# A change to a kernel

A Trainium2 kernel in raw Bass for eight cores. Each change is traced through the code before it is run; then its result is given, and at the end why.

## The inputs

From the reference program:

~~~python
kernel_name = 'mk_cond_resid_d4_seqx_r8_c6db6d'
~~~

The reference program's inputs, by name, type and shape, before any split over the cores:

~~~text
x: float32 [8, 128, 512]
itok_B_1_7: int32 [8]
itok_Bx16_0_63: int32 [8, 16]
itok_B_207_1644: int32 [8]
itok_B_0_2: int32 [8]
pos_BxS: int32 [8, 128]
itok_B_0_7: int32 [8]
mask_BxS_bf1: bool [8, 128]
L0_cond_weight: float32 [512, 512]
L0_cond_bias: float32 [512]
L0_cond_lora_a_weights: float32 [8, 16, 512]
L0_cond_lora_b_weights: float32 [8, 512, 16]
L0_cond_scaling_factors: float32 [8]
L1_cond_Wq: float32 [4096, 512]
L1_cond_Wk: float32 [1024, 512]
L1_cond_Wv: float32 [1024, 512]
L1_cond_Wo: float32 [512, 4096]
L1_cond_q_norm_w: float32 [128]
L1_cond_k_norm_w: float32 [128]
L1_cond_k_cache: float32 [64, 32, 8, 128]
L1_cond_v_cache: float32 [64, 32, 8, 128]
L2_cond_W: float32 [512, 512]
L2_cond_lora_A: float32 [5, 512, 32]
L2_cond_lora_B_w: float32 [512, 32]
L3_cond_wq: float32 [512, 4096]
L3_cond_wk: float32 [512, 1024]
L3_cond_wv: float32 [512, 1024]
L3_cond_wo: float32 [4096, 512]
L3_cond_aq: float32 [8, 512, 16]
L3_cond_bq: float32 [8, 16, 4096]
L3_cond_ak: float32 [8, 512, 16]
L3_cond_bk: float32 [8, 16, 1024]
L3_cond_av: float32 [8, 512, 16]
L3_cond_bv: float32 [8, 16, 1024]
L3_cond_ao: float32 [8, 4096, 16]
L3_cond_bo: float32 [8, 16, 512]
~~~

## The kernel

This version passes the check below. Parts that the changes do not touch are left out, as marked.

~~~python
from contextlib import ExitStack
import numpy as np
import concourse.bass as bass
from concourse import mybir
F32 = mybir.dt.float32
F32R = mybir.dt.float32r
I32 = mybir.dt.int32
U8 = mybir.dt.uint8
ALU = mybir.AluOpType
ACT = mybir.ActivationFunctionType
NCORES = 8
B, S, DM = 8, 128, 512
P = 128
CH = DM // P
HD = 128
HALF = HD // 2
G, HG = 8, 4
QW = HG * HD
KVW = 2 * HD
PW = QW + KVW
PAGES, PSIZE, NPP = 64, 32, 16
CACHE = NPP * PSIZE
CC = CACHE // P
KEYS = CACHE + S
KH = KEYS // 2
NCH = CC + 1
GPG = 2
ADAPTERS0, ADAPTERS2, ADAPTERS3 = 8, 5, 8
RANK0, RANK2, RANK3 = 16, 32, 16
OW = DM + RANK3
OH = OW // 2
BLOCK = 32
STACK = 3 * BLOCK
B3_PLACED = 16 * 2 * 3
SCALE = 1.0 / float(np.sqrt(HD))
EPS = 1e-6
MASKED1 = 1e30
FMAX = float(np.finfo(np.float32).max)
LORA_SCALING2 = 16 / 32
TWO_PI = 2.0 * float(np.pi)
# ... lines 41 to 43 left out
SIN_MAX = 3.1415925
ROUND = 1.5 * 2.0**23
W0_AT, WQKV1_AT, W2_AT, WQKV3_AT = 0, 1, 1 + G, 2 + G
IN_SLOTS, OUT_GROUPS = 8, 3
FIRST_SPLIT = WQKV1_AT + 2
ROW_A0, ROW_B0, ROW_A2, ROW_A3, ROW_BO3, ROW_KV = range(6)
N_ROWS = ROW_KV + CC * G // GPG
class Pair:
    def __init__(self, hi, lo):
        self.hi, self.lo = hi, lo
    def __getitem__(self, key):
        return Pair(self.hi[key], self.lo[key])
class AttentionSems:
    def __init__(self, sem, layer):
        self.q_done = sem(layer + "_q_done")
        self.kv_done = sem(layer + "_kv_done")
        self.q_sb = sem(layer + "_q_sb")
        self.kv_sb = sem(layer + "_kv_sb")
        self.v_hi = sem(layer + "_v_hi")
        self.v_lo = sem(layer + "_v_lo")
        self.rope_a = sem(layer + "_rope_a")
        self.rope_b = sem(layer + "_rope_b")
        self.roped_done = sem(layer + "_roped_done")
        self.qk_t = sem(layer + "_qk_t")
# ... lines 68 to 96 left out
    def __init__(self, sem, layer):
        super().__init__(sem, layer)
        self.ao_sb = sem(layer + "_ao_sb")
class DenseSems:
    def __init__(self, sem, layer):
        self.a_in = sem(layer + "_a_in")
        self.a_hi = sem(layer + "_a_hi")
        self.a_split = sem(layer + "_a_split")
        self.b_in = sem(layer + "_b_in")
        self.low_done = sem(layer + "_low_done")
        self.low_sb = sem(layer + "_low_sb")
        self.sum_done = sem(layer + "_sum_done")
        self.x_added = sem(layer + "_x_added")
def build(nc, d, out):
    with ExitStack() as ctx:
        def sb(name, shape, dt=F32):
            return ctx.enter_context(nc.sbuf_tensor(name, shape, dt))
        def pair(name, shape):
            return Pair(sb(name + "_hi", shape, F32R), sb(name + "_lo", shape, F32R))
        def ps(name, width=512):
            return ctx.enter_context(nc.psum_tensor(name, [P, width], F32))
        def sem(name):
            return ctx.enter_context(nc.semaphore(name))
# ... lines 120 to 133 left out
        pT = pair("pT", [P, 3, QW])
        qkv = sb("qkv", [P, PW])
        rope_a = sb("rope_a", [P, QW + HD])
        rope_b = sb("rope_b", [P, QW + HD])
        roped = sb("roped", [P, QW + HD])
        cos_q, sin_q, cos_k, sin_k, cos_3, sin_3 = (
            sb(n, [P, 1, HD]) for n in ("cos_q", "sin_q", "cos_k", "sin_k", "cos_3", "sin_3"))
        mask1 = sb("mask1", [P, KEYS])
        mask3 = sb("mask3", [P, S])
# ... lines 143 to 156 left out
        key_i = probs[:, 2, 0:CACHE].bitcast(I32)
        key_f = rope_b[:, 0:CACHE]
        sumsq = sb("sumsq", [P, HG + 1])
        rstd = sb("rstd", [P, 2, HG + 1])
# ... lines 161 to 178 left out
        neg_half = sb("neg_half", [P, HG + 1])
        tp0, tp1, pq, po = ps("tp0"), ps("tp1"), ps("pq"), ps("po")
        sc = [ps("sc0", 1024), ps("sc1", 1024)]
        kcT_ps, qT_ps, kT_ps1, kT_ps3 = (sc[1][:, 512:1024], sc[1][:, 0:QW], sc[0][:, 512:512 + S],
                                         tp1[:, KVW:KVW + S])
        pkv = tp1[:, 0:KVW]
        o_ps1, o_ps3 = pq[:], sc[1][:, 512:1024]
        po2 = sc[0][:, 512:512 + OH]
        pT_ps = [tp0[:], tp1[:], sc[0][:, 0:512], tp0[:], tp1[:]]
# ... lines 188 to 211 left out
        D0, A1, D2, A3 = DenseSems(sem, "d0"), CachedSems(sem, "a1"), DenseSems(sem, "d2"), AdaptedSems(sem, "a3")
        def out_arrived(m, h):
            return w_out_arrived[m % OUT_GROUPS][h], 16 * (m // OUT_GROUPS + 1)
        def in_width(n):
            return DM if n in (W0_AT, W2_AT) else PW
        def in_slot(n, c):
            k = n * CH + c
            return k % IN_SLOTS, 16 * (k // IN_SLOTS + 1)
        def wait_multiplied(eng, n):
            if n in (W0_AT, W2_AT):
                eng.wait_ge((D0 if n == W0_AT else D2).sum_done, 1)
            else:
                A, g = (A1, n - WQKV1_AT) if n < W2_AT else (A3, n - WQKV3_AT)
                eng.wait_ge(A.q_done, g + 1)
                eng.wait_ge(A.kv_done, g + 1)
        def split_count(n):
            return n - FIRST_SPLIT + 1
        def wait_in_free(eng, n):
            if n - 2 >= FIRST_SPLIT:
                wait_multiplied(eng, n - 2)
        def in_hi(eng, copy, n, c):
            slot, arrived = in_slot(n, c)
            wait_in_free(eng, n)
            eng.wait_ge(w_in_arrived[slot], arrived)
            w = in_width(n)
            copy(w_in.hi[:, n % 2, c, 0:w], w_in_st[:, slot, 0:w]).then_inc(w_in_hi[c], 1)
        def in_lo(eng, ops, n, c):
            slot, _ = in_slot(n, c)
            eng.wait_ge(w_in_hi[c], split_count(n))
            w = in_width(n)
            ops.tensor_tensor(w_in.lo[:, n % 2, c, 0:w], w_in_st[:, slot, 0:w],
                              w_in.hi[:, n % 2, c, 0:w].bitcast(F32), ALU.subtract)\
               .then_inc(w_in_split[c], 1)
        def wait_out_free(eng, m, h):
            used = m - OUT_GROUPS
            if used >= 0:
                A, g = (A1, used) if used < G else (A3, used - G)
                eng.wait_ge(A.out_done, HG * g + h + 1)
        def three(outp, left, right, start, stop):
            nc.tensor.matmul(outp, left.hi, right.hi, start=start, stop=False)
            nc.tensor.matmul(outp, left.hi, right.lo, start=False, stop=False)
            return nc.tensor.matmul(outp, left.lo, right.hi, start=False, stop=stop)
        def normalise(ops, first, end):
            p = probs[:, first:end, :]
            r = recip[:, first:end].rearrange("p (h o) -> p h o", o=1).to_broadcast([P, end - first, KEYS])
            return ops.tensor_tensor(p, p, r, ALU.mult)
        def kv_of(g, at, width):
            lo = (g % GPG) * KVW + at
            return kv_st[:, (g // GPG) % 2, :, lo:lo + width]
        def kv_arrived(g):
            return kv_in[(g // GPG) % 2], 16 * CC * (g // GPG // 2 + 1)
        block = ctx.enter_context(nc.Block())
        @block.sync
        def _(sp):
            def load_in(n):
                src = (d["w0"] if n == W0_AT else d["w2"] if n == W2_AT else
                       d["wqkv1"][n - WQKV1_AT] if n < W2_AT else d["wqkv3"][n - WQKV3_AT])
                used = n - IN_SLOTS // CH
                if 0 <= used < FIRST_SPLIT:
                    wait_multiplied(sp, used)
                for c in range(CH):
                    slot, _ = in_slot(n, c)
                    if used >= FIRST_SPLIT:
                        sp.wait_ge(w_in_split[c], split_count(used))
                    sp.dma_start(w_in_st[:, slot, 0:in_width(n)], src[:, c]).then_inc(w_in_arrived[slot], 16)
            def load_out(m):
                src = d["wo1"][m] if m < G else d["wo3"][m - G]
                for h in range(HG):
                    wait_out_free(sp, m, h)
                    sp.dma_start(w_out[:, m % OUT_GROUPS, h, 0:DM], src[:, h]).then_inc(out_arrived(m, h)[0], 16)
            def place_b3(g):
                if g >= 2:
                    sp.wait_ge(A3.q_done, g - 1)
                    sp.wait_ge(A3.kv_done, g - 1)
                for i, part in enumerate((b3_lo, b3_hi, b3_hi)):
                    for below, lo, hi in ((0, 0, QW + HD), (RANK3, QW + HD, PW)):
                        at = i * BLOCK + below
                        sp.dma_start(b3[at:at + RANK3, g % 2, lo:hi].bitcast(F32),
                                     part[g * RANK3:(g + 1) * RANK3, lo:hi]).then_inc(b3_placed[g % 2], 16)
# ... lines 291 to 323 left out
        def _(pe):
            def transposes(outs_ins):
                for o, i in outs_ins:
                    last = nc.tensor.matmul(o, i, ident[:], start=True, stop=True, is_transpose=True)
                return last
            def keep_warm(n):
                transposes([(po[:, 0:P], ident[:])] * n)
            def flip_x(added):
                for half in range(2):
                    if added is not None:
                        pe.wait_ge(added, half + 1)
                    transposes([(flipped[half][:, i], x[:, (2 * half + i) * P:(2 * half + i + 1) * P])
                                for i in range(2)]).then_inc(t_done, 1)
            def low_rank(bank, a, cols, last_of):
                for c in range(CH):
                    last = three(bank, a[:, cols(c)], xT[:, c], c == 0, c == CH - 1)
                last.then_inc(last_of, 1)
            def weigh_whole(bank, n, lo, hi, stop, flips=None, between=None):
                for c in range(CH):
                    slot, arrived = in_slot(n, c)
                    if flips is not None:
                        pe.wait_ge(t_f, 2 * flips - 1 + c // 2)
                    pe.wait_ge(w_in_arrived[slot], arrived)
                    last = nc.tensor.matmul(bank, xT_f[:, c], w_in_st[:, slot, lo:hi], start=(c == 0),
                                            stop=stop and c == CH - 1)
                    if c == CH - 2 and between is not None:
                        between()
                return last
            def weigh(bank, n, lo, hi, stop, flips=None, between=None):
                for c in range(CH):
# ... lines 354 to 363 left out
                for c in range(CH):
                    last = nc.tensor.matmul(bank, xT.lo[:, c], w_in.hi[:, n % 2, c, lo:hi],
                                            start=False, stop=stop and c == CH - 1)
                return last
            def dense0():
                def low_ranks():
                    pe.wait_ge(D0.a_in, 16)
                    for c in range(CH):
                        last = nc.tensor.matmul(tp1[0:RANK0, 0:S], a0[:, c * RANK0:(c + 1) * RANK0], xT_f[:, c],
                                                start=(c == 0), stop=(c == CH - 1))
                    last.then_inc(D0.low_done, 1)
# ... lines 375 to 384 left out
            def dense2():
                def low_ranks():
                    pe.wait_ge(D2.a_split, 1)
                    low_rank(tp1[0:RANK2, 0:S], a2, lambda c: slice(c * RANK2, (c + 1) * RANK2), D2.low_done)
                weigh(dense_ps, W2_AT, 0, DM, False, 3, low_ranks)
                pe.wait_ge(D2.b_in, 16)
                pe.wait_ge(D2.low_sb, 1)
                nc.tensor.matmul(dense_ps, low[0:RANK2], b_dense[0:RANK2, 0:DM], start=False, stop=True)\
                    .then_inc(D2.sum_done, 1)
                flip_x(D2.x_added)
                keep_warm(5)
            def attention(A, cached):
                first_in, first_out = (WQKV1_AT, 0) if cached else (WQKV3_AT, G)
                o_ps, kT_ps = (o_ps1, kT_ps1) if cached else (o_ps3, kT_ps3)
                def flip_cached(g):
                    pe.wait_ge(*kv_arrived(g))
                    k = kv_of(g, 0, HD)
                    transposes([(kcT_ps[:, c * P:(c + 1) * P], k[:, c]) for c in range(CC)])\
                        .then_inc(A.kc_t, 1)
                def project_kv(g):
                    n = first_in + g
                    if n < FIRST_SPLIT:
                        if g == 0:
                            pe.wait_ge(t_f, 4)
                        last = weigh_whole(pkv, n, QW, PW, True)
                    else:
                        last = weigh(pkv, n, QW, PW, cached)
                    if not cached:
                        if g == 0:
                            pe.wait_ge(low3_hi, 5)
                            pe.wait_ge(low3_lo, 2)
                        pe.wait_ge(b3_placed[g % 2], B3_PLACED * (g // 2 + 1))
                        last = nc.tensor.matmul(pkv, low3[:, 1], b3[:, g % 2, QW:PW], start=False, stop=True)
                    last.then_inc(A.kv_done, 1)
                def project_q(g):
                    if cached and g >= 2:
                        pe.wait_ge(A.o_sb, g - 1)
                    n = first_in + g
                    if n < FIRST_SPLIT:
                        last = weigh_whole(pq[:], n, 0, QW, True)
                    else:
                        last = weigh(pq[:], n, 0, QW, cached, 4 if n == WQKV3_AT else None,
                                     low_ranks3 if n == WQKV3_AT else None)
                    if not cached:
                        if g == 0:
                            pe.wait_ge(low3_hi, 3)
                            pe.wait_ge(low3_lo, 1)
                        pe.wait_ge(b3_placed[g % 2], B3_PLACED * (g // 2 + 1))
                        last = nc.tensor.matmul(pq[:], low3[:, 0], b3[:, g % 2, 0:QW], start=False, stop=True)
                    last.then_inc(A.q_done, 1)
                def low_ranks3():
                    pe.wait_ge(a3_split, 2)
                    for c in range(CH):
                        last = three(low3_ps, a3[:, c], xT[:, c], c == 0, c == CH - 1)
                    last.then_inc(low3_done, 1)
                def flip_q(g):
                    pe.wait_ge(A.roped_done, 2 if cached and g == 0 else 2 * g + 1)
                    transposes([(qT_ps[:, h * P:(h + 1) * P], roped[:, h * HD:(h + 1) * HD])
                                for h in range(HG)]).then_inc(A.qk_t, 1)
                def flip_k(g):
                    pe.wait_ge(A.roped_done, 2 * g + 2)
                    if not cached:
                        pe.wait_ge(A.v_hi, g + 1)
                    transposes([(kT_ps, roped[:, QW:QW + HD])]).then_inc(A.qk_t, 1)
                def scores(g, heads):
                    for h in heads:
                        q = qT[:, h * HD:(h + 1) * HD]
                        if cached:
                            if h >= 2:
                                pe.wait_ge(A.masked, HG * g + h - 1)
                            for i, (ql, kr) in enumerate(((q.hi, kT.hi), (q.hi, kT.lo), (q.lo, kT.hi))):
                                for t in range(2):
                                    last = nc.tensor.matmul(sc[h % 2][:, 512 * t:512 * t + KH], ql,
                                                            kr[:, t * KH:(t + 1) * KH],
                                                            start=(i == 0), stop=(i == 2))
                            last.then_inc(A.score_done, 1)
                        else:
                            last = nc.tensor.matmul(sc[0][:, h * S:(h + 1) * S], qT3[:, h * HD:(h + 1) * HD],
                                                    kT3[:], start=True, stop=True)
                    if not cached:
                        last.then_inc(A.score_done, 1)
                def project_out(g, heads):
                    banks = ((po[:], 0, DM),) if cached else ((po[:, 0:OH], 0, OH), (po2, OH, OW))
                    m = first_out + g
                    pe.wait_ge(A.o_sb, g + 1)
                    if not cached:
                        pe.wait_ge(A.ao_sb, g + 1)
                    for h in heads:
                        pe.wait_ge(*out_arrived(m, h))
                        for bank, lo, hi in banks:
                            last = nc.tensor.matmul(bank, oT[:, h * HD:(h + 1) * HD], w_out[:, m % OUT_GROUPS, h, lo:hi],
                                                    start=(g == 0 and h == 0), stop=(g == G - 1 and h == HG - 1))
                        last.then_inc(A.out_done, 1)
                def flip_p(g, c):
                    if c >= 3:
                        pe.wait_ge(A.p_lo, NCH * g + c - 2)
                    transposes([(pT_ps[c][:, h * P:(h + 1) * P], probs[:, h, c * P:(c + 1) * P])
                                for h in range(HG)]).then_inc(A.p_t, 1)
                def times_v(g, c, chunks):
                    if c == 0:
                        if cached:
                            pe.wait_ge(A.q_sb, min(g + 2, G))
                            pe.wait_ge(A.vc_lo, g + 1)
                        pe.wait_ge(A.v_lo, g + 1)
                    pe.wait_ge(A.p_lo, chunks * g + c + 1)
                    three(o_ps, v[:, g % 2, c if cached else CC], pT[:, c % 3], c == 0, c == chunks - 1)\
                        .then_inc(A.pv_done, 1)
                def step1(g):
                    last = g == G - 1
                    if g == 1:
                        pe.wait_ge(x1_hi, 1)
                        pe.wait_ge(x1_lo, 1)
                    pe.wait_ge(A.qk_lo, 2 * g + 2)
                    pe.wait_ge(A.kc_lo, g + 1)
                    scores(g, [0, 1])
                    if not last:
                        project_kv(g + 1)
                    scores(g, [2, 3])
                    if not last:
                        project_q(g + 1)
                        pe.wait_ge(A.masked, HG * g + HG)
                        flip_cached(g + 1)
                    if g >= 1:
                        project_out(g - 1, [0, 1, 2])
                    pe.wait_ge(A.scaled, 2 * g + (1 if last else 2))
                    if last:
                        pe.wait_ge(A.pool_scaled, 1)
                    pe.wait_ge(A.norm_done, g + 1)
                    flip_p(g, 0)
                    if not last:
                        pe.wait_ge(A.kv_sb, g + 2)
                        pe.wait_ge(A.v_hi, g + 2)
                    flip_p(g, 1)
                    if g >= 1:
                        project_out(g - 1, [3])
                    flip_p(g, 2)
                    times_v(g, 0, NCH)
                    flip_p(g, 3)
                    times_v(g, 1, NCH)
                    flip_p(g, 4)
                    if not last:
                        flip_q(g + 1)
                    times_v(g, 2, NCH)
                    if not last:
                        flip_k(g + 1)
                    times_v(g, 3, NCH)
                    times_v(g, 4, NCH)
                def step3(g):
                    last = g == G - 1
                    pe.wait_ge(A.qk_hi, 2 * g + 2)
                    scores(g, range(HG))
                    if not last:
                        project_q(g + 1)
                    if g == 0:
                        pe.wait_ge(A.norm_done, g + 1)
                        flip_p(g, 0)
                    if not last:
                        project_kv(g + 1)
                    if g >= 1:
                        project_out(g - 1, [0, 1])
                    if g > 0:
                        pe.wait_ge(A.norm_done, g + 1)
                        flip_p(g, 0)
                    if not last:
                        flip_q(g + 1)
                        if g > 0:
                            flip_k(g + 1)
                    if g > 0:
                        project_out(g - 1, [2, 3])
                    times_v(g, 0, 1)
                    if g == 0:
                        flip_k(g + 1)
                if cached:
                    project_kv(0)
                    flip_cached(0)
                    project_q(0)
                    keep_warm(16)
                else:
                    project_q(0)
                    project_kv(0)
                    keep_warm(6)
                flip_q(0)
                flip_k(0)
                keep_warm(12)
                for g in range(G):
                    (step1 if cached else step3)(g)
                project_out(G - 1, range(HG))
            pe.wait_ge(ident_made, 2)
            keep_warm(14)
            pe.wait_ge(x_in, 16)
            flip_x(None)
            keep_warm(12)
            dense0()
# ... lines 578 to 586 left out
            for half in range(2):
                at = slice(half * DM // 2, (half + 1) * DM // 2)
                nc.tensor.matmul((tp1, pq)[half][:, 0:DM // 2], o_lowT, b_dense[0:RANK3, at], start=True, stop=True)\
                    .then_inc(final_sum, 1)
        @block.scalar
        def _(act):
            def copy(o, i, **kw):
                return nc.scalar.activation(o, i, ACT.Copy, **kw)
            def flip_whole(n):
                for half in range(2):
                    act.wait_ge(t_done, 2 * n - 1 + half)
                    copy(xT_f[:, 2 * half:2 * half + 2], flipped[half]).then_inc(t_f, 1)
            def flip_hi(n):
                for half in range(2):
                    act.wait_ge(t_done, 2 * n - 1 + half)
                    copy(xT.hi[:, 2 * half:2 * half + 2], flipped[half]).then_inc(t_hi, 1)
            def low_of(D, rank, scale):
                act.wait_ge(D.low_done, 1)
                act.wait_ge(half_made, 1)
                copy(low[0:rank], tp1[0:rank, 0:S], scale=scale).then_inc(D.low_sb, 1)
            def take_kv(A, g):
                if g >= 1:
                    act.wait_ge(A.v_lo, g)
                act.wait_ge(A.kv_done, g + 1)
                copy(qkv[:, QW:PW], pkv).then_inc(A.kv_sb, 1)
                copy(v.hi[:, g % 2, CC, :], pkv[:, HD:KVW]).then_inc(A.v_hi, 1)
            def take_q(A, g):
                act.wait_ge(A.q_done, g + 1)
                copy(qkv[:, 0:QW], pq[:]).then_inc(A.q_sb, 1)
            def keys_hi(g):
                act.wait_ge(A1.kc_t, g + 1)
                copy(kT.hi[:, 0:CACHE], kcT_ps).then_inc(A1.kc_hi, 1)
            def values_hi(g):
                act.wait_ge(*kv_arrived(g))
                copy(v.hi[:, g % 2, 0:CC, :], kv_of(g, HD, HD)).then_inc(A1.vc_hi, 1)
            def take_flipped_q(A, g, q):
                act.wait_ge(A.qk_t, 2 * g + 1)
                copy(q, qT_ps).then_inc(A.qk_hi, 1)
            def take_flipped_k(A, g, k, kT_ps):
                act.wait_ge(A.qk_t, 2 * g + 2)
                copy(k, kT_ps).then_inc(A.qk_hi, 1)
            def exp(A, g, h, width):
                act.wait_ge(A.masked, HG * g + h + 1)
                p = probs[:, h, 0:width]
                nc.scalar.activation(p, p, ACT.Exp, bias=neg_max[:, h:h + 1], scale=-1.0,
                                     accum_out=denom[:, h:h + 1]).then_inc(A.exp_done, 1)
            def p_hi(A, g, c, chunks):
                act.wait_ge(A.p_t, chunks * g + c + 1)
                copy(pT.hi[:, c % 3, :], pT_ps[c]).then_inc(A.p_hi, 1)
            def scale_heads(g, heads):
                for h in heads:
                    if h % 2 == 0:
                        act.wait_ge(A1.recip_done, 2 * g + h // 2 + 1)
                    copy(probs[:, h, :], probs[:, h, :], scale=recip[:, h:h + 1]).then_inc(A1.scaled, 1)
            def step1(g):
                last = g == G - 1
# ... lines 643 to 681 left out
            def split_b3():
                act.wait_ge(b3_in, 16)
                copy(b3_all.hi, b3_st).then_inc(b3_hi_made, 1)
# ... lines 685 to 748 left out
            take_flipped_k(A3, 0, kT3[:], kT_ps3)
            for c in range(2):
                in_hi(act, copy, WQKV3_AT + 2, c)
            for g in range(G):
                step3(g)
            act.wait_ge(final_t, 1)
            copy(o_lowT, tp0[0:RANK3, 0:S]).then_inc(final_sb, 1)
        @block.vector
        def _(dve):
            vec = nc.vector
            count = [0]
            def link(ins):
                count[0] += 1
                ins.then_inc(dve_step, 1)
                dve.wait_ge(dve_step, count[0])
            def lo_part(dst, src, hi_sem, value, lo_sem):
                dve.wait_ge(hi_sem, value)
                vec.tensor_tensor(dst.lo, src, dst.hi.bitcast(F32), ALU.subtract).then_inc(lo_sem, 1)
            def flip_lo(n):
                for half in range(2):
                    lo_part(xT[:, 2 * half:2 * half + 2], flipped[half], t_hi, 2 * (n - 2) - 1 + half, t_lo)
            def split_a(D, st, dst):
                dve.wait_ge(D.a_in, 16)
                vec.tensor_copy(dst.hi[:], st[:]).then_inc(D.a_hi, 1)
                lo_part(dst[:], st[:], D.a_hi, 1, D.a_split)
            def add_to_x(bank, added):
                for half in range(2):
                    at = slice(half * DM // 2, (half + 1) * DM // 2)
                    vec.tensor_tensor(x[:, at], x[:, at], bank[:, at], ALU.add).then_inc(added, 1)
            def add_sum(D):
                dve.wait_ge(D.sum_done, 1)
                add_to_x(dense_ps, D.x_added)
            def row_numbers():
                dve.wait_ge(small_in, 16)
                link(vec.tensor_copy(small_f[:], small[:]))
                dve.wait_ge(fixed_in, 16)
                r = small_f[:, 0:N_ROWS]
                link(vec.tensor_tensor(r, r, fixed[:, 0:N_ROWS], ALU.mult))
                link(vec.tensor_tensor(r, r, fixed[:, N_ROWS:2 * N_ROWS], ALU.add))
                vec.tensor_copy(rows[:], r).then_inc(rows_made, 1)
            def turns_of_angles():
                length, at = small_f[:, N_ROWS:N_ROWS + 1], small_f[:, N_ROWS + 1:N_ROWS + 2]
                vec.tensor_copy(pos[:, 1:2], at)
                link(vec.tensor_tensor(pos[:, 0:1], length, fixed[:, 2 * N_ROWS:2 * N_ROWS + 1], ALU.add))
                dve.wait_ge(const_in, 16)
                for layer in range(2):
                    ins = vec.tensor_scalar(ang[:, layer * HALF:(layer + 1) * HALF], freqs[:, layer],
                                            pos[:, layer:layer + 1], None, ALU.mult)
                link(ins)
                for k in range(2):
                    ins = vec.tensor_scalar(turns[:, k], ang, 1.0 / TWO_PI, 0.25 * k, ALU.mult, ALU.add)
                link(ins)
                link(vec.tensor_scalar(turns, turns, ROUND, -ROUND, ALU.add, ALU.add))
            def less_turns(i):
                link(vec.tensor_scalar(part, turns, (PI_1, PI_2, PI_3)[i], None, ALU.mult))
                both = ang.rearrange("p (o e) -> p o e", o=1).to_broadcast([P, 2, 2 * HALF])
                link(vec.tensor_tensor(args, both if i == 0 else args, part, ALU.subtract))
            def sine_arguments():
                link(vec.tensor_scalar(args[:, 1], args[:, 1], TWO_PI / 4, None, ALU.add))
                vec.tensor_scalar(args, args, SIN_MAX, -SIN_MAX, ALU.min, ALU.max).then_inc(args_made, 1)
            def tables():
                dve.wait_ge(sines_made, 1)
                dve.wait_ge(norms_made, 1)
                cos1 = sines[:, 1, 0]
                for t_cos, k in ((cos_q, 0), (cos_k, 1)):
                    vec.tensor_tensor(t_cos[:, 0, 0:HALF], cos1, norm_w[:, 2 * k], ALU.mult)
                    ins = vec.tensor_tensor(t_cos[:, 0, HALF:HD], cos1, norm_w[:, 2 * k + 1], ALU.mult)
                ins.then_inc(cosines_made, 1)
            def norm_weights():
                dve.wait_ge(norms_in, 16)
                link(vec.tensor_scalar(norm_w[:, 0:2], norm_w[:, 0:2], -SCALE, None, ALU.mult))
                vec.tensor_scalar(norm_n[:], norm_w[:].rearrange("p (t u) e -> p t u e", u=2)[:, :, 1, :],
                                  -1.0, None, ALU.mult).then_inc(norms_made, 1)
            def key_numbers():
                dve.wait_ge(keys_made, 1)
                link(vec.tensor_copy(key_f, key_i))
            def cache_mask():
                vec.tensor_scalar(mask1[:, 0:CACHE], key_f, small_f[:, N_ROWS:N_ROWS + 1], MASKED1,
                                  ALU.is_ge, ALU.mult).then_inc(masks_made, 1)
            def token_mask():
                dve.wait_ge(attn_in, 16)
                vec.tensor_copy(mask3[:], attn_u8[:]).then_inc(mask3_made, 1)
            def keys_lo(g):
                lo_part(kT[:, 0:CACHE], kcT_ps, A1.kc_hi, g + 1, A1.kc_lo)
            def q_lo(g):
                lo_part(qT[:], qT_ps, A1.qk_hi, 2 * g + 1, A1.qk_lo)
            def k_lo(g):
                lo_part(kT[:, CACHE:KEYS], kT_ps1, A1.qk_hi, 2 * g + 2, A1.qk_lo)
            def p_lo(A, g, c, chunks):
                lo_part(pT[:, c % 3, :], pT_ps[c], A.p_hi, chunks * g + c + 1, A.p_lo)
            def product(dst, src, at, table, lo, hi, n):
                view = lambda t, a: t[:, at:at + n * HD].rearrange("p (h e) -> p h e", e=HD)[:, :, a:a + hi - lo]
                return vec.tensor_tensor(view(dst, lo), view(qkv, src),
                                         table[:, :, lo:hi].to_broadcast([P, n, hi - lo]), ALU.mult)
            def norm_sums(g):
                dve.wait_ge(A1.q_sb, g + 1)
                for h in range(HG + 1):
                    if h == HG:
                        dve.wait_ge(A1.kv_sb, g + 1)
                    head = qkv[:, h * HD:(h + 1) * HD]
                    vec.tensor_tensor_reduce(
                        out=rope_a[:, h * HD:(h + 1) * HD], in0=head, in1=head, scale=1.0 / HD, scalar=EPS,
                        op0=ALU.mult, op1=ALU.add, accum_out=sumsq[:, h:h + 1]).then_inc(A1.summed, 1)
            def norm_sum0(h, scratch):
                head = qkv[:, h * HD:(h + 1) * HD]
                vec.tensor_tensor_reduce(
                    out=scratch, in0=head, in1=head, scale=1.0 / HD, scalar=EPS,
                    op0=ALU.mult, op1=ALU.add, accum_out=sumsq[:, h:h + 1]).then_inc(A1.summed, 1)
            def rope_k0():
                dve.wait_ge(A1.kv_sb, 1)
                norm_sum0(HG, qT3[:, 0:HD])
                product(rope_a, 0, QW, cos_k, 0, HD, 1).then_inc(A1.rope_a, 1)
                dve.wait_ge(A1.rope_a, 1)
                dve.wait_ge(A1.rope_b, 1)
                vec.tensor_tensor(roped[:, QW:QW + HD], rope_a[:, QW:QW + HD], rope_b[:, QW:QW + HD], ALU.add)\
                   .then_inc(A1.k_added, 1)
            def rope_q0():
                dve.wait_ge(A1.q_sb, 1)
                product(rope_a, 0, 0, cos_q, 0, HD, HG)
                product(rope_b, 0, 0, sin_q, HALF, HD, HG).then_inc(A1.rope_a, 1)
                dve.wait_ge(A1.rope_a, 2)
                dve.wait_ge(A1.rope_b, 2)
                vec.tensor_tensor(roped[:, 0:QW], rope_a[:, 0:QW], rope_b[:, 0:QW], ALU.add).then_inc(A1.roped_done, 1)
                for h in range(HG):
                    norm_sum0(h, oT[:, h * HD:(h + 1) * HD])
            def rope1(g):
                dve.wait_ge(A1.summed, (HG + 1) * (g + 1))
                product(rope_a, 0, 0, cos_q, 0, HD, HG)
                product(rope_a, 0, QW, cos_k, 0, HD, 1).then_inc(A1.rope_a, 1)
            def rope_sum1(g):
                dve.wait_ge(A1.rope_a, g + 2)
                dve.wait_ge(A1.rope_b, 2 * g + 2)
                vec.tensor_tensor(roped[:], rope_a[:], rope_b[:], ALU.add).then_inc(A1.roped_done, 1)
            def rope3(g, between=None):
                dve.wait_ge(A3.q_sb, g + 1)
                product(rope_a, 0, 0, cos_3, 0, HD, HG)
                product(rope_b, 0, 0, sin_3, HALF, HD, HG).then_inc(A3.rope_a, 1)
                dve.wait_ge(A3.rope_a, 2 * g + 1)
                dve.wait_ge(A3.rope_b, 2 * g + 1)
                vec.tensor_tensor(roped[:, 0:QW], rope_a[:, 0:QW], rope_b[:, 0:QW], ALU.add)\
                   .then_inc(A3.roped_done, 1)
                if between is not None:
                    between()
                dve.wait_ge(A3.kv_sb, g + 1)
                product(rope_a, 0, QW, cos_3, 0, HD, 1).then_inc(A3.rope_a, 1)
                dve.wait_ge(A3.rope_a, 2 * g + 2)
                dve.wait_ge(A3.rope_b, 2 * g + 2)
                vec.tensor_tensor(roped[:, QW:QW + HD], rope_a[:, QW:QW + HD], rope_b[:, QW:QW + HD], ALU.add)\
                   .then_inc(A3.roped_done, 1)
            def least1(g, h):
                dve.wait_ge(A1.score_done, HG * g + h + 1)
                halves = lambda t: t.rearrange("p (t k) -> p t k", t=2)
                vec.tensor_tensor_reduce(
                    out=halves(probs[:, h, :]), in0=halves(sc[h % 2][:])[:, :, 0:KH], in1=halves(mask1[:]),
                    scale=rstd[:, g % 2, h:h + 1], scalar=FMAX, op0=ALU.add, op1=ALU.min,
                    accum_out=neg_max[:, h:h + 1]).then_inc(A1.masked, 1)
            def step1(g):
                last = g == G - 1
                dve.wait_ge(A1.scale_done, g + 1)
                least1(g, 0)
                least1(g, 1)
                if g == 0:
                    in_lo(dve, vec, g + 3, 2)
                dve.wait_ge(A1.exp_done, HG * g + 2)
                vec.reciprocal(recip[:, 0:2], denom[:, 0:2]).then_inc(A1.recip_done, 1)
                least1(g, 2)
                least1(g, 3)
                if 0 < g and not last:
                    in_lo(dve, vec, g + 3, 2)
                if g == 0:
                    in_lo(dve, vec, g + 3, 3)
                dve.wait_ge(A1.exp_done, HG * g + HG)
                vec.reciprocal(recip[:, 2:HG], denom[:, 2:HG]).then_inc(A1.recip_done, 1)
                dve.wait_ge(A1.recip_done, 2 * g + 2)
                normalise(vec, 3 if last else 2, HG).then_inc(A1.norm_done, 1)
                if not last:
                    norm_sums(g + 1)
                if not last:
                    rope1(g + 1)
                for c in range(NCH):
                    p_lo(A1, g, c, NCH)
                    if g == 0 and c == 0:
                        rope_sum1(g + 1)
                    if c == 4 and not last:
                        q_lo(g + 1)
                    if not last and c == 2:
                        keys_lo(g + 1)
                if not last:
                    k_lo(g + 1)
                    if g > 0:
                        in_lo(dve, vec, g + 3, 3)
            def step3(g):
                last = g == G - 1
                dve.wait_ge(A3.score_done, g + 1)
                for h in range(HG):
                    vec.tensor_tensor_reduce(
                        out=probs[:, h, 0:S], in0=sc[0][:, h * S:(h + 1) * S], in1=mask3[:], scale=-SCALE,
                        scalar=FMAX, op0=ALU.add, op1=ALU.min, accum_out=neg_max[:, h:h + 1])\
                       .then_inc(A3.masked, 1)
                dve.wait_ge(A3.exp_done, HG * g + HG)
                vec.reciprocal(recip[:], denom[:]).then_inc(A3.recip_done, 1)
                dve.wait_ge(A3.recip_done, g + 1)
                p = probs[:, :, 0:S]
                vec.tensor_tensor(p, p, recip[:].rearrange("p (h o) -> p h o", o=1).to_broadcast([P, HG, S]),
                                  ALU.mult).then_inc(A3.norm_done, 1)
                if g == 0:
                    rope3(g + 1, lambda: p_lo(A3, g, 0, 1))
                elif not last:
                    rope3(g + 1)
                if 0 < g < G - 2:
                    in_lo(dve, vec, WQKV3_AT + g + 2, 2)
                if g > 0:
                    p_lo(A3, g, 0, 1)
                if 0 < g < G - 2:
                    in_lo(dve, vec, WQKV3_AT + g + 2, 3)
            row_numbers()
            turns_of_angles()
            key_numbers()
            for i in range(3):
                less_turns(i)
            sine_arguments()
            cache_mask()
            norm_weights()
            tables()
            dve.wait_ge(cosines_made, 1)
            add_sum(D0)
            rope_k0()
# ... lines 976 to 1014 left out
            for half in range(2):
                at = slice(half * DM // 2, (half + 1) * DM // 2)
                dve.wait_ge(final_sum, half + 1)
                vec.tensor_tensor(x[:, at], x[:, at], (tp1, pq)[half][:, 0:DM // 2], ALU.add).then_inc(x_final, 1)
        @block.gpsimd
        def _(pool):
            gp = nc.gpsimd
            def gather(dst, table, column, parts=P):
                return gp.indirect_dma_start(
                    dst, None, table, bass.IndirectOffsetOnAxis(rows[0:parts, column:column + 1], 0))
            def gather_kv(t, chunks=range(CC)):
                for c in chunks:
                    gather(kv_st[:, t % 2, c], d["kv"], ROW_KV + t * CC + c).then_inc(kv_in[t % 2], 16)
            def sines1():
                pool.wait_ge(sines_made, 1)
                pool.wait_ge(norms_made, 1)
                sin1 = sines[:, 0, 0]
                for t_sin, k in ((sin_q, 0), (sin_k, 1)):
                    gp.tensor_tensor(t_sin[:, 0, 0:HALF], sin1, norm_n[:, k], ALU.mult)
                    ins = gp.tensor_tensor(t_sin[:, 0, HALF:HD], sin1, norm_w[:, 2 * k], ALU.mult)
                ins.then_inc(tables_made, 1)
            def tables3():
                sin3, cos3 = sines[:, 0, 1], sines[:, 1, 1]
                gp.tensor_copy(cos_3[:, 0, 0:HALF], cos3)
                gp.tensor_copy(cos_3[:, 0, HALF:HD], cos3)
                gp.tensor_scalar(sin_3[:, 0, 0:HALF], sin3, -1.0, None, ALU.mult)
                gp.tensor_copy(sin_3[:, 0, HALF:HD], sin3).then_inc(tables_made, 1)
            def split_values(g):
                pool.wait_ge(A1.vc_hi, g + 1)
                dst = v[:, g % 2, 0:CC, :]
                gp.tensor_tensor(dst.lo, kv_of(g, HD, HD), dst.hi.bitcast(F32), ALU.subtract).then_inc(A1.vc_lo, 1)
            def split_v(A, g):
                pool.wait_ge(A.v_hi, g + 1)
                dst = v[:, g % 2, CC, :]
                gp.tensor_tensor(dst.lo, qkv[:, QW + HD:PW], dst.hi.bitcast(F32), ALU.subtract).then_inc(A.v_lo, 1)
            def rope_part(at, n, sin, lo, hi):
                src = qkv[:, at:at + n * HD].rearrange("p (h e) -> p h e", e=HD)
                dst = rope_b[:, at:at + n * HD].rearrange("p (h e) -> p h e", e=HD)
                return gp.tensor_tensor(dst[:, :, lo:hi], src[:, :, HALF - lo:HALF - lo + HALF],
                                        sin[:, :, lo:hi].to_broadcast([P, n, HALF]), ALU.mult)
            def rope0():
                pool.wait_ge(A1.kv_sb, 1)
                rope_part(QW, 1, sin_k, 0, HALF)
                rope_part(QW, 1, sin_k, HALF, HD).then_inc(A1.rope_b, 1)
                pool.wait_ge(A1.summed, 1)
                gp.tensor_tensor(rstd[:, 0, HG:HG + 1], sumsq[:, HG:HG + 1], neg_half[:, 0:1], ALU.pow)\
# ... lines 1061 to 1063 left out
                gp.tensor_tensor(roped[:, QW:QW + HD], roped[:, QW:QW + HD],
                                 rstd[:, 0, HG:HG + 1].to_broadcast([P, HD]), ALU.mult).then_inc(A1.roped_done, 1)
                pool.wait_ge(A1.q_sb, 1)
                rope_part(0, HG, sin_q, 0, HALF).then_inc(A1.rope_b, 1)
                pool.wait_ge(A1.summed, HG + 1)
                gp.tensor_tensor(rstd[:, 0, 0:HG], sumsq[:, 0:HG], neg_half[:, 0:HG], ALU.pow).then_inc(A1.scale_done, 1)
            def rope1(g):
                pool.wait_ge(A1.q_sb, g + 1)
                for at, n, sin in ((0, HG, sin_q), (QW, 1, sin_k)):
                    if n == 1:
                        pool.wait_ge(A1.kv_sb, g + 1)
                    rope_part(at, n, sin, 0, HALF)
                    rope_part(at, n, sin, HALF, HD).then_inc(A1.rope_b, 1)
                pool.wait_ge(A1.summed, (HG + 1) * (g + 1))
                gp.tensor_tensor(rstd[:, g % 2, :], sumsq[:], neg_half[:], ALU.pow).then_inc(A1.scale_done, 1)
                if g > 1:
                    pool.wait_ge(A1.rope_b, 2 * g + 2)
                    pool.wait_ge(A1.rope_a, g + 2)
                    gp.tensor_tensor(roped[:], rope_a[:], rope_b[:], ALU.add).then_inc(A1.roped_done, 1)
                pool.wait_ge(A1.scale_done, g + 1)
                pool.wait_ge(A1.roped_done, 2 * g + 1)
                gp.tensor_tensor(roped[:, QW:QW + HD], roped[:, QW:QW + HD],
                                 rstd[:, g % 2, HG:HG + 1].to_broadcast([P, HD]), ALU.mult).then_inc(A1.roped_done, 1)
            def rope3(g):
                pool.wait_ge(A3.q_sb, g + 1)
                rope_part(0, HG, sin_3, 0, HALF).then_inc(A3.rope_b, 1)
                pool.wait_ge(A3.kv_sb, g + 1)
                rope_part(QW, 1, sin_3, 0, HALF)
                rope_part(QW, 1, sin_3, HALF, HD).then_inc(A3.rope_b, 1)
            def step1(g):
                last = g == G - 1
# ... lines 1095 to 1114 left out
            def split_b3():
                pool.wait_ge(b3_hi_made, 1)
                gp.tensor_tensor(b3_all.lo, b3_st, b3_hi, ALU.subtract).then_inc(b3_split, 1)
            def place_ao(g):
                used = g - OUT_GROUPS
                if used >= 0:
                    pool.wait_ge(A3.out_done, HG * (used + 1))
                gp.tensor_copy(w_out[:, (G + g) % OUT_GROUPS, :, DM:OW],
                               ao_st[:, g].rearrange("p (h r) -> p h r", r=RANK3)).then_inc(A3.ao_sb, 1)
            def step3(g):
                last = g == G - 1
                if not last:
                    rope3(g + 1)
                    split_v(A3, g + 1)
                if g >= 1:
                    place_ao(g)
                if 0 < g < G - 2:
                    for c in range(2):
                        in_lo(pool, gp, WQKV3_AT + g + 2, c)
            def split_a3():
                pool.wait_ge(a3_in, 16)
                pool.wait_ge(a3_zeroed, 2)
                src = a3_st[:].rearrange("p (c k) -> p c k", c=CH)
                places = ((slice(0, RANK3), slice(0, RANK3)), (slice(BLOCK, 2 * BLOCK), slice(RANK3, 3 * RANK3)))
                for to, at in places:
                    gp.tensor_copy(a3.hi[:, :, to], src[:, :, at]).then_inc(a3_hi, 1)
                pool.wait_ge(a3_hi, 2)
                for to, at in places:
                    gp.tensor_tensor(a3.lo[:, :, to], src[:, :, at], a3.hi[:, :, to].bitcast(F32), ALU.subtract)\
                      .then_inc(a3_split, 1)
            gp.memset(ident[:], 0.0).then_inc(ident_made, 1)
# ... lines 1146 to 1196 left out
def kernel(**inputs):
# ... lines 1198 to 1201 left out
    def w_rows(w):
        return w.reshape(CH, P, -1).transpose(1, 0, 2)
    def qkv_groups(wq, wk, wv):
        parts = [w.reshape(CH, P, G, -1).transpose(2, 1, 0, 3) for w in (wq, wk, wv)]
        return np.concatenate(parts, axis=3)
    def o_groups(w):
        return w.reshape(G, HG, HD, DM).transpose(0, 2, 1, 3)
    def a_tables(t):
        return t.reshape(t.shape[0], CH, P, -1).transpose(0, 2, 1, 3).reshape(t.shape[0] * P, -1)
    half = np.arange(HALF, dtype=np.float32)
    freqs = np.stack([
# ... lines 1213 to 1220 left out
        at = slice(ROW_KV + t * CC, ROW_KV + (t + 1) * CC)
# ... lines 1222 to 1254 left out
    def own(b):
        numbers = np.empty((P, N_ROWS + 2), np.int32)
        for column, name in ((ROW_A0, "itok_B_1_7"), (ROW_B0, "itok_B_1_7"),
                             (ROW_A2, "itok_B_0_2"), (ROW_A3, "itok_B_0_7"), (ROW_BO3, "itok_B_0_7"), (N_ROWS, "itok_B_207_1644")):
            numbers[:, column] = a[name][b]
        page_of = np.repeat(a["itok_Bx16_0_63"][b].reshape(CC, NPP // CC), PSIZE, axis=1).T
        for t in range(pairs):
            numbers[:, ROW_KV + t * CC:ROW_KV + (t + 1) * CC] = page_of
        numbers[:, N_ROWS + 1] = a["pos_BxS"][b]
        return {"x": a["x"][b], "small": numbers, "attn": a["mask_BxS_bf1"][b].view(np.uint8).reshape(1, S)}
    shared = {k: lay(t) for k, t in shared.items()}
    maps = [{**shared, **{k: lay(t) for k, t in own(b).items()}} for b in range(NCORES)]
    nc = bacc.Bacc("TRN2", target_bir_lowering=False, num_devices=NCORES)
    d = {k: nc.dram_tensor(f"in_{k}", t.shape, mybir.dt.from_np(t.dtype), kind="ExternalInput").ap()
         for k, t in maps[0].items()}
    out = nc.dram_tensor("out", (S, DM), F32, kind="ExternalOutput").ap()
    build(nc, d, out)
    r = run_bass_kernel_spmd(nc, [{f"in_{k}": t for k, t in m.items()} for m in maps],
                             core_ids=list(range(NCORES)))
    return np.stack([r.results[b]["out"] for b in range(NCORES)])
~~~

## The check

Each version is built for the chip and then run in the instruction-level simulator with its race detector on. The run must end, and the outputs must be finite and agree with the reference within bounds. A version can fail by a data race, a semaphore race, a deadlock, NaN or inf, wrong values, a read of memory that it has not written, or a refusal by the build. The simulator fills memory that was never written with NaN and refuses most reads of bytes that still belong to an earlier tile.

## Change 1, to the kernel above

~~~diff
--- before.py
+++ after.py
@@ -484,6 +484,7 @@
                     if c == 0:
                         if cached:
                             pe.wait_ge(A.q_sb, min(g + 2, G))
+                            pe.wait_ge(A.rope_a, min(g + 3, G + 1))
                             pe.wait_ge(A.vc_lo, g + 1)
                         pe.wait_ge(A.v_lo, g + 1)
                     pe.wait_ge(A.p_lo, chunks * g + c + 1)
@@ -836,9 +837,9 @@
                 lo_part(kT[:, CACHE:KEYS], kT_ps1, A1.qk_hi, 2 * g + 2, A1.qk_lo)
             def p_lo(A, g, c, chunks):
                 lo_part(pT[:, c % 3, :], pT_ps[c], A.p_hi, chunks * g + c + 1, A.p_lo)
-            def product(dst, src, at, table, lo, hi, n):
+            def product(dst, src, at, table, lo, hi, n, whole=qkv):
                 view = lambda t, a: t[:, at:at + n * HD].rearrange("p (h e) -> p h e", e=HD)[:, :, a:a + hi - lo]
-                return vec.tensor_tensor(view(dst, lo), view(qkv, src),
+                return vec.tensor_tensor(view(dst, lo), view(whole, src),
                                          table[:, :, lo:hi].to_broadcast([P, n, hi - lo]), ALU.mult)
             def norm_sums(g):
                 dve.wait_ge(A1.q_sb, g + 1)
@@ -846,8 +847,9 @@
                     if h == HG:
                         dve.wait_ge(A1.kv_sb, g + 1)
                     head = qkv[:, h * HD:(h + 1) * HD]
+                    again = head if h == HG else pq[:, h * HD:(h + 1) * HD]
                     vec.tensor_tensor_reduce(
-                        out=rope_a[:, h * HD:(h + 1) * HD], in0=head, in1=head, scale=1.0 / HD, scalar=EPS,
+                        out=rope_a[:, h * HD:(h + 1) * HD], in0=again, in1=head, scale=1.0 / HD, scalar=EPS,
                         op0=ALU.mult, op1=ALU.add, accum_out=sumsq[:, h:h + 1]).then_inc(A1.summed, 1)
             def norm_sum0(h, scratch):
                 head = qkv[:, h * HD:(h + 1) * HD]
@@ -873,16 +875,16 @@
                     norm_sum0(h, oT[:, h * HD:(h + 1) * HD])
             def rope1(g):
                 dve.wait_ge(A1.summed, (HG + 1) * (g + 1))
-                product(rope_a, 0, 0, cos_q, 0, HD, HG)
+                product(rope_a, 0, 0, cos_q, 0, HD, HG, pq)
                 product(rope_a, 0, QW, cos_k, 0, HD, 1).then_inc(A1.rope_a, 1)
             def rope_sum1(g):
                 dve.wait_ge(A1.rope_a, g + 2)
                 dve.wait_ge(A1.rope_b, 2 * g + 2)
                 vec.tensor_tensor(roped[:], rope_a[:], rope_b[:], ALU.add).then_inc(A1.roped_done, 1)
             def rope3(g, between=None):
-                dve.wait_ge(A3.q_sb, g + 1)
-                product(rope_a, 0, 0, cos_3, 0, HD, HG)
-                product(rope_b, 0, 0, sin_3, HALF, HD, HG).then_inc(A3.rope_a, 1)
+                dve.wait_ge(A3.q_done, g + 1)
+                product(rope_a, 0, 0, cos_3, 0, HD, HG, pq)
+                product(rope_b, 0, 0, sin_3, HALF, HD, HG, pq).then_inc(A3.rope_a, 1)
                 dve.wait_ge(A3.rope_a, 2 * g + 1)
                 dve.wait_ge(A3.rope_b, 2 * g + 1)
                 vec.tensor_tensor(roped[:, 0:QW], rope_a[:, 0:QW], rope_b[:, 0:QW], ALU.add)\
~~~

### Trace

1. Hunks in order.
- `times_v`: a PE wait on `A.rope_a`, value `min(g + 3, G + 1)`, in the cached branch at c == 0.
- `product`: new parameter `whole=qkv`, replacing the fixed source `qkv`.
- `norm_sums`: `in0` becomes `pq[:, h*HD:(h+1)*HD]` for heads 0..3; `in1` stays in `qkv`. Head 4 (the key) is unchanged.
- DVE `rope1`: the q product reads `pq` instead of `qkv`.
- DVE `rope3`: the wait moves from `A3.q_sb` to `A3.q_done`, and both q products read `pq`.
The buffers are bank `pq` (512 fp32, 2 KiB, one bank), `qkv`, `rope_a` and `rope_b`. No allocation changes.

2. The new PE wait, by counting. `A1.rope_a` gets +1 in `rope_k0` (1), +1 in `rope_q0` (2), and +1 in each DVE `rope1(g + 1)` for g = 0..6 (3..9). At g = 0 the wait asks for 3, given by `rope1(1)`. At g = 3 it asks for 6, given by `rope1(4)`. At g = 6 it asks for 9, given by `rope1(7)`. At g = 7 it asks for min(10, 9) = 9, already there. The existing `dve.wait_ge(A1.rope_a, g + 2)` with argument 1 also asks for 3, so the count agrees.

3. Can that wait close a cycle? DVE `rope1(g + 1)` needs `norm_sums(g + 1)`, which needs `A1.q_sb` ≥ g+2 and `A1.kv_sb` ≥ g+2. Those follow PE `project_q(g + 1)` and `project_kv(g + 1)`, which stand before `times_v(g, 0, NCH)` in PE `step1`. In DVE order `p_lo(A1, g, 0, NCH)` comes after `rope1(g + 1)`, and `times_v` already waits `A.p_lo` ≥ 5g+1 on the next lines. The new wait therefore asks for something the old one already implied. No cycle arises from the printed lines; the ACT `step1` body is left out.

4. Does `pq` still hold q when `norm_sums` and `rope1` read it? `o_ps1` is `pq[:]`, so `times_v(g, 0, ...)` overwrites it with start=True. For g = 0: `project_q(1)` fills `pq`, `q_done` = 2, ACT copies, `q_sb` = 2. DVE then waits `A1.q_sb` ≥ 2 and reads four heads, and `rope1(1)` reads all 512 columns. The last product of `rope1` raises `rope_a` to 3; its completion stands after the earlier `pq` read because the vector queue is strict FIFO, the pattern `rope_q0` also relies on with its uncounted first product. PE writes `o_ps1` only after that. For g = 3 the same holds with `q_sb` = 5 and `rope_a` = 6. At g = 7 there is no next q and no read.

5. Does anything else touch bank `pq` during those layer-1 reads? The ACT reader `copy(qkv[:, 0:QW], pq[:]).then_inc(A.q_sb, 1)` has completed, since DVE waited for its semaphore. The attention output of g−1 left the bank before `project_q(g + 1)`, through `pe.wait_ge(A.o_sb, g - 1)` (with argument 4 it asks 3, the outputs of groups 0..2). The next PE writer is gated by step 4. Layer 1 closes.

6. Operands. `tensor_tensor_reduce` now takes `in0` in PSUM and `in1` in SBUF; the Trainium skill's PSUM page allows a vector instruction one PSUM tensor input, and this is one. The products take `pq` and a table in SBUF, also one. All start at partition 0, fp32. With `at = 0`, n = 4, the view covers columns 0:512 of `pq`; for `sin_3`, `view(pq, 0)` with `lo` = 64, `hi` = 128 gives 64 columns per head from offset 0, as it did from `qkv`. The `QW` product keeps `qkv` by default. Values are identical, since `qkv[:, 0:QW]` is a plain fp32 copy of the same bank. The name `pq` is in scope in `build`.

7. Layer 3, data order. PE ends `project_q(g)` with `last.then_inc(A.q_done, 1)`, after the `low3`/`b3` matmul, so `q_done` ≥ g+1 means a complete bank. `dve.wait_ge(A3.q_done, g + 1)` orders the read after the write. The next PE write of `pq` is `project_q(g + 1)`, after `flip_q(g)` in PE order, which waits `roped_done` ≥ 2g+1. That increment follows the DVE products and also `A3.rope_b` ≥ 2g+1, which Pool gives only after `pool.wait_ge(A3.q_sb, g + 1)`. For g = 1: `roped_done` ≥ 3 needs `rope_b` ≥ 3, which needs `q_sb` ≥ 2. Neither the DVE reads nor the ACT copy can meet the next PE write. Removing DVE's `q_sb` wait does not open that edge.

8. Did the removed wait protect `rope_a` or `rope_b`? DVE writes all of the q part of `rope_a` and the upper halves of `rope_b`; Pool writes the lower halves (`rope_part(0, HG, sin_3, 0, HALF)`), which are disjoint. Their previous reader in layer 3 is DVE's own q sum of group g−1, and `q_done` ≥ g+1 shows it complete: `project_q(g)` stands after `flip_q(g - 1)` in PE order, which waits `roped_done` ≥ 2g−1. The Pool readers of layer 1 finished before the last `flip_k`, which precedes every `A3.q_done` on PE. This closes.

9. Layer 3, the bank itself. Who else reads `pq` after `q_done` = g+1? `take_q(A, g)` on ACT: `act.wait_ge(A.q_done, g + 1)` then `copy(qkv[:, 0:QW], pq[:]).then_inc(A.q_sb, 1)`. The A3 call lies in left-out lines, but Pool's `rope3` still waits `A3.q_sb`, and `take_q` is the printed routine that raises it. Before the change DVE waited on that copy. Now DVE waits `A3.q_done` ≥ g+1, the very event that releases ACT. For g = 1, `q_done` = 2 releases both: ACT reads 512 columns on 128 partitions while DVE's `product(rope_a, 0, 0, cos_3, 0, HD, HG, pq)` and then the `sin_3` product read the same bank and quadrants. No semaphore runs from `q_sb` to DVE before these products; DVE's first later link is `A3.rope_b`, after both reads. In the other direction, ACT does not wait for `A3.rope_a` in `take_q`.

10. Do two reads count? The PSUM page of the Trainium skill says that any two engines on one bank and quadrant at the same time collide, ScalarE read with VectorE read included, with `PSUM_COLLISION` and mostly wrong data. Bytes being equal or disjoint makes no difference. The printed code keeps such pairs apart: `lo_part` waits for ACT's hi copy before DVE reads the same bank, and `flip_k` waits `A.v_hi` before PE uses other columns of `tp1`. The new pair in `rope3` has no such edge. Timing might separate them if DVE is late from its softmax work, but nothing orders them, and a detector working from ordering finds the pair either way. For g = 0 the caller is in left-out lines; g = 1..7 are printed.

11. Weighing. The layer-1 part closes: counts 3..9 match, and the bank is guarded by `q_sb` before and `rope_a` after. No deadlock, illegal operand or value change appears. The one fault is in layer 3: ACT's `take_q` and DVE's `rope3` read bank `pq` unordered after `q_done`. The forecast is a reported PSUM bank conflict there; the remaining doubt is whether the check counts a conflict of two reads.

Verdict before the run: it fails with a data race (chance of passing: 33 in 100).

### Result

The version failed with a data race.

~~~text
PsumBankConflict: PSUM bank conflict (core 0): Activation READ(pq) and the earlier DVE READ(pq) both use PSUM bank 2, partitions 0-31, and nothing orders them: the earlier instruction is DVE instruction #317 and engine Activation is only synchronized with DVE instructions through #313.
Prior Instruction I-3396 : DVE TensorTensor out=[dt.float32@rope_b_set+64:[[640, 128], [128, 4], [1, 64]]] in=[dt.float32@pq_set:[[512, 128], [128, 4], [1, 64]], dt.float32@sin_3_set+64:[[128, 128], [0, 4], [1, 64]]] op=AluOpType.mult  update:S[a3_rope_a]++1
Current Instruction I-2660 : ACT Activation wait:S[a3_q_done]>=1 out=[dt.float32@qkv_set:[[768, 128], [1, 512]]] in=[dt.float32@pq_set:[[512, 128], [1, 512]], 0, 1, 0] func=ActivationFunctionType.Copy  update:S[a3_q_sb]++1
~~~

## Trying a fix

Steps 9 and 10 found this pair: I-3396 is `rope3`'s `sin_3` product on `pq`, I-2660 `take_q`'s copy, waiting for `a3_q_done` >= 1, so g = 0. The DVE needs an edge behind that copy; restoring its `A3.q_sb` wait supplies it while both products still read `pq`.

~~~diff
--- before.py
+++ after.py
@@ -883,5 +883,5 @@
                 vec.tensor_tensor(roped[:], rope_a[:], rope_b[:], ALU.add).then_inc(A1.roped_done, 1)
             def rope3(g, between=None):
-                dve.wait_ge(A3.q_done, g + 1)
+                dve.wait_ge(A3.q_sb, g + 1)
                 product(rope_a, 0, 0, cos_3, 0, HD, HG, pq)
                 product(rope_b, 0, 0, sin_3, HALF, HD, HG, pq).then_inc(A3.rope_a, 1)
~~~

At every g the ACT copy of `pq` now completes before both DVE products. The next `project_q` stays behind `flip_q(g)` and its `roped_done` count 2g+1, so no write meets these reads. The wait stood there before the change, so it adds no cycle. Layer 1 keeps `q_sb` in front and `rope_a` counts 3 to 9 behind. A conflict with a left-out user of bank 2 is the small remaining risk. Chance of passing: 93 in 100.

The patched version passed the check.

The run confirms that DVE's layer-3 reads of `pq` are now ordered behind ACT's copy; the patched version was not run on a chip. The patch cures the fault: it restores one wait and gives up only the overlap of the products with that copy. Everything else in the change stays, but no part was tested alone. The rule fixes no direction: ACT's copy ordered behind both DVE products would also keep the two reads apart. The calls of `take_q` in layer 3, and that of `rope3` for g = 0, stand in left-out lines.

## Why change 1 failed

The rule that decides the case is on the Trainium skill's PSUM page: two engines on one bank and quadrant must be kept apart in time, a ScalarE read and a VectorE read included.

Before the change, DVE's layer-3 products read `qkv`, and the wait for `A3.q_sb` held them behind the copy that filled it. The same wait also keeps a direct read of `pq` behind ACT's.

A chip would be harmed whenever the reads overlap: that page measured the collision error and mostly wrong data for such a pair. Whether they overlap here was not measured.

The trace in hindsight. The forecast was right, and by the true cause. Step 9 named the pair and the missing edge, which the message confirms for g = 0, and step 10 supplied the rule that two reads count.

Step 9 worked g = 1, while the message reports g = 0, whose `rope3` call is in left-out lines as step 10 said. For g = 1 to 7, step 9's claim that nothing orders the pair is not settled by the printed lines. DVE's `step3` waits for all of the previous group's `A3.exp_done` before `rope3`, so an ACT `step3` that calls `take_q` before the last of those exponentials would already put the copy first; that ACT code is left out. The ACT call of `take_q` for layer 3 was also left out, and the message confirms that it is made. The result settles step 11's doubt whether the check counts two reads. The patched version keeps all the layer-1 changes and passes, which supports steps 2 to 6 in the simulator.

To carry over. When a second engine is made to read a PSUM bank directly instead of an SBUF copy, check that something orders its read against the copying engine's, in either direction. Waiting for the matmul that releases both does not; two reads of one bank and quadrant by different engines need an order.
